# A change to a kernel

A Trainium2 kernel in raw Bass. Each change is traced through the code before it is run; then its result is given, and at the end why.

## The inputs

From the reference program:

~~~python
kernel_name = 'mk_prb_d2_jaxref_r8_09b2d6'
~~~

The reference program's inputs, by name, type and shape:

~~~text
L0_attn_x: float32 [8, 512, 128]
L0_attn_norm_w: float32 [128]
L0_attn_Wq: float32 [128, 128]
L0_attn_Wk: float32 [128, 128]
L0_attn_Wv: float32 [128, 128]
L0_attn_Wqf: float32 [8, 16]
L0_attn_Wkf: float32 [8, 16]
L0_attn_Wout: float32 [256, 128]
L0_ffn_w1_w: float32 [512, 128]
L0_ffn_w1_s: float32 [512]
L0_ffn_w2_w: float32 [512, 128]
L0_ffn_w2_s: float32 [512]
L0_ffn_h1_w: float32 [512, 512]
L0_ffn_h1_s: float32 [512]
L0_ffn_h2_w: float32 [512, 512]
L0_ffn_h2_s: float32 [512]
L0_ffn_w3_w: float32 [128, 512]
L0_ffn_w3_s: float32 [128]
L1_attn_Wq: float32 [128, 128]
L1_attn_bq: float32 [128]
L1_attn_Wk: float32 [128, 128]
L1_attn_bk: float32 [128]
L1_attn_Wv: float32 [128, 128]
L1_attn_bv: float32 [128]
L1_attn_Wo: float32 [128, 128]
L1_attn_bo: float32 [128]
L1_attn_ln_gamma: float32 [128]
L1_attn_ln_beta: float32 [128]
L1_ffn_Wg: float32 [8, 128]
L1_ffn_W1: float32 [8, 128, 512]
L1_ffn_b1: float32 [8, 512]
L1_ffn_W2: float32 [8, 512, 128]
L1_ffn_b2: float32 [8, 128]
~~~

## The kernel

This version passes the check below. Parts that the changes do not touch are left out, as marked.

~~~python
from contextlib import ExitStack
import math
import concourse.bass as bass
from concourse import mybir
F32 = mybir.dt.float32
F32R = mybir.dt.float32r
BF16 = mybir.dt.bfloat16
I32 = mybir.dt.int32
U32 = mybir.dt.uint32
ALU = mybir.AluOpType
ACT = mybir.ActivationFunctionType
AX_X = mybir.AxisListType.X
P = 128
NB, T = 8, 512
FIRST, LAST = 0, NB - 1
NT = T // P
H, D = 16, 8
G, HG = 4, 4
ROWS = 32
FC = 4
E = 8
WIN = 64
WQ = P + WIN
LIN, CAUSAL, SLIDE = range(3)
# ... lines 25 to 30 left out
PROBS = 1280
SLIDE_AT = {j: WQ * j for j in range(NT)}
SLIDE_N = {j: min(WQ, T - P * j) for j in range(NT)}
SLOTS = 4
# ... lines 35 to 49 left out
def tri_units(tag):
    return [f"{tag}{u}" for p in range(H // 2) for u in (f"{2 * p}a", f"{2 * p}b", f"{2 * p + 1}a", f"{2 * p + 1}b", f"_{p}")]
def slide_units(tag):
    return [f"{tag}{h}{u}" for h in range(H) for u in "ab"]
GROUP = 10
PAIRS = G * GROUP
LIN_UNITS, CMAX_UNITS, CAUSAL_UNITS = tri_units("lin"), tri_units("cmax"), tri_units("causal")
# ... lines 57 to 59 left out
def maxima(before):
    sliding = [("smax", n) for n in range(len(SMAX_UNITS))]
    return sliding[:AHEAD] + [("cmax", n) for n in range(PAIRS)] + sliding[AHEAD:] if before else sliding
# ... lines 63 to 67 left out
    return 8 if before else 0
def turned_by(d):
    return {AHEAD + HALF + 2: 0, AHEAD + PAIRS + 2: 1}.get(d)
# ... lines 71 to 77 stand in the diff
    units, a = [], 0
    def score(a):
        n = a % PAIRS
# ... lines 81 to 85 left out
    for d, (kind, n) in enumerate(maxima(before)):
        while a < scores_by(before, d):
            units += score(a)
            a += 1
# ... lines 90 to 96 stand in the diff
        a += 1
    return units
def slide_order(before, this, after):
# ... lines 100 to 106 stand in the diff
        units += [f"cols{CAUSAL}"] if n == 13 and before else []
        units += [f"{which}{c}" for c in range(FC) for which in ("gate", "up")] if n == GATES_AT and after else []
        units += ["mixed_causal"] if n == 18 and before else []
# ... lines 110 to 117 stand in the diff
    units += ["h2_0"] if after else []
    units += ["mixed_first"] if this else []
    units += ["h2_1"] if after else []
    units += ["h2_2"] if after else []
    units += ["hT2", "k2", "q2", "xnT2", "v2", "logits"] if this else []
    units += ["h2_3"] if after else []
# ... lines 124 to 128 left out
def tail_order():
    units = ["prefix"]
    def score(n):
        return [CAUSAL_UNITS[n]] + ([f"rows{CAUSAL}_{CAUSAL_TURN[n]}"] if n in CAUSAL_TURN else [])
    for n in range(PAIRS):
        units += [CMAX_UNITS[n]] + (["gatesT"] if n == 15 else []) + (["causal_max0"] if n == HALF else [])
# ... lines 135 to 141 left out
BANKS = 7
def units_of(before, this, after):
    if this:
        return pairs_order(before) + slide_order(before, this, after) + dense_order(this, after)
    return tail_order() if before else slide_order(before, this, after) + dense_order(this, after)
UNITS = {part: units_of(*has) for part, has in PARTS.items()}
# ... lines 148 to 158 stand in the diff
    return place
PLACE = {part: places_of(part, units) for part, units in UNITS.items()}
def units_in(part, bank):
    return sum(at == bank for at, _ in PLACE[part].values())
# ... lines 163 to 168 left out
SHAPES = {
    "x": (NB, T, P), "wq": (P, P), "wqT": (P, P), "wk": (P, P), "wv": (P, P), "wqfT": (16, P), "wkfT": (16, P),
    "wout": (2, P, P), "norm_w": (P, 1),
    "w1T": (P, T), "w2T": (P, T), "h1T": (T, T), "h2T": (T, T), "w3T": (T, P),
# ... lines 173 to 177 left out
    "slot_q": (H, D, T), "slot_k": (H, D, T),
}
def build(nc, dram, out):
    with ExitStack() as ctx:
# ... lines 182 to 185 left out
        wq, wk, wv, wqm = (sb(n, [P, P]) for n in ("wq_s", "wk_s", "wv_s", "wqm_s"))
# ... lines 187 to 189 left out
        with ExitStack() as later:
            h1T, h2T = sb("h1T_high", [P, FC, T], F32R, later), sb("h2T_high", [P, FC, T], F32R, later)
        h1T_whole, h2T_whole = sb("h1T_s", [P, FC, T]), sb("h2T_s", [P, FC, T])
# ... lines 193 to 204 left out
        x_in, xa, xs, xn, hrow = (sb(n, [P, NT, P]) for n in ("x_in", "xa", "xs", "xn", "hrow"))
        xnT, hT = sb("xnT_s", [P, T]), sb("hT_s", [P, T])
        bn, mv, pw, rs = sb("bn", [P, NT, 6]), sb("mv", [P, NT, 2]), sb("pw", [P, 2, NT]), sb("rs", [P, 2, NT])
        Q2 = sb("Q2", [P, G, T], F32R)
        with ExitStack() as aside:
            K2b = sb("K2", [P, H, T], F32R, aside)
        whole_b = sb("whole_b", [P, H, T])[:, H // 2:H // 2 + FC, :]
        V1, V2 = (sb(n, [P, NT, G // 2, HG, 3 * (D + 1)]) for n in ("V1", "V2"))
        with ExitStack() as aside:
            high = sb("probs_high", [P, SLOTS, 2 * PROBS], F32R, aside)
# ... lines 215 to 225 left out
        gatesT = sb("gatesT_s", [P, T])
# ... lines 227 to 234 left out
        with ExitStack() as early:
            Q1, QM, K1 = sb("Q1", [P, G, T], F32R, early), sb("QM", [P, G, T], F32R, early), sb("K1", [P, H, T], F32R, early)
# ... lines 237 to 239 left out
        high_a, high_b = ([high[:, n + c // 2, LOW + T * (c % 2):LOW + T * (c % 2 + 1)] for c in range(FC)] for n in (0, 2))
        hidden_c = [probs[:, 2 + c // 3, T * (c % 3):T * (c % 3 + 1)] for c in range(FC)]
        spare = sb("spare", [P, T // 2])
        masked = [x.bitcast(BF16)[:, T * n:T * (n + 1)]
                  for x, parts in ((hT[:, :], 2), (xnT[:, :], 2), (hrow[:, :, :].rearrange("p t n -> p (t n)"), 2), (spare[:, :], 1)) for n in range(parts)]
        HALVES = {"k1": slice(0, H // 2), "k2": slice(H // 2, H)}
        low_a, low_h1 = [K1[:, c, :] for c in range(FC)], K1[:, FC:2 * FC, :]
        low_b, low_h2 = [K2b[:, H // 2 + c, :] for c in range(FC)], K2b[:, H // 2 + FC:H, :]
        whole_a = W2[:, 0:FC, :, :].rearrange("p e c n -> p e (c n)")
        work = h2T_whole[:, 2:FC, :].rearrange("p c t -> p (c t)")
        late = h1T_whole[:, :, :].rearrange("p c t -> p (c t)")
# ... lines 251 to 254 left out
        tile_hidden = [h2T_whole[:, n, :] for n in range(2)]
# ... lines 256 to 259 left out
        bank = [pb(f"bank{i}") for i in range(BANKS)]
        heads = pb("heads")
        scratch = {n: nc.dram_tensor(f"slots_of_{n}", (H, ROWS, T), F32, kind="Internal").ap() for n in ("q1", "k1", "qm1", "q2", "k2")}
        low_of = {n: nc.dram_tensor(f"low_of_{n}", (P, FC, T), F32, kind="Internal").ap() for n in ("h1", "h2")}
        sorted_rows = nc.dram_tensor("sorted_rows", (K2 * REGION, ROW), F32, kind="Internal").ap()
        counts = {
            "setup_weights": 0, "first_weights": 0, "gate_weights": 0, "masks_ready": 0, "h1_weights": 0, "h2_weights": 0, "later_weights": 0, "expert_weights": 0, "w3_scaled": 0,
            "cleared": 0, "halves_set": 0, "slots_set": 0, "slots2_set": 0, "keys1_cleared": 0, "keys2_cleared": 0, "setup_pe": 0, "setup_dve": 0, "setup_done": 0,
# ... lines 268 to 272 left out
            "slots_q1": 16, "slots_k1": PLACED, "slots_qm1": 16, "slots_q2": 16, "slots_k2": PLACED, "placed_c": 2 * PLACED, "placed_s": PLACED,
            "masked0": H // 2, "masked1": H // 2, "masked2": H // 2, "slide_edge": H // 2, "slide_middle": H // 2,
# ... lines 275 to 281 stand in the diff
        for n in range(XB):
            counts[f"tile_loaded{n}"] = 0
        for n in range(OB):
            counts[f"tile_added{n}"] = 0
        for n in range(BANKS):
            counts[f"full{n}"] = counts[f"taken{n}"] = 0
        S = {name: ctx.enter_context(nc.semaphore(name)) for name in counts}
# ... lines 289 to 291 left out
        def in_bank(run, unit):
            part, b = run
            at, n = PLACE[part][unit]
            n += units_before(part, at)
            if part == "steady":
                each = units_in(part, at)
# ... lines 298 to 322 left out
        slots_to = {"q1": Q1, "qm1": QM, "k1": K1, "q2": Q2, "k2": K2b}
        @block.sync
        def _(sp):
            sp.dma_start(x_in[:, :, :], x_v[0]).then_inc(S["x_loaded"], 16)
# ... lines 327 to 329 left out
            first_loads = [(norm_w[:, :], dram["norm_w"]), (wq[:, :], dram["wq"]), (wk[:, :], dram["wk"]), (wv[:, :], dram["wv"])]
# ... lines 331 to 364 left out
            def fetch(name, groups=slice(0, G), sem="slots", restored=False):
# ... lines 366 to 373 left out
            def save_low(name, low, made):
                sp.wait_ge(S["low_made"], made)
                sp.dma_start(low_of[name], low.bitcast(F32)).then_inc(S[f"low_saved_{name}"], 16)
            def load_low(name, low):
                sp.wait_ge(S[f"low_saved_{name}"], 16)
                sp.dma_start(low.bitcast(F32), low_of[name]).then_inc(S[f"low_{name}"], 16)
# ... lines 380 to 401 left out
            def load_x(after_norm_of, which):
# ... lines 403 to 405 left out
                sp.dma_start(x_in[:, :, :], x_v[which]).then_inc(S["x_loaded"], 16)
            def body(run, before, this, after):
# ... lines 408 to 418 left out
                if this and after:
                    sp.wait_ge(taken_sem(run, SLIDE_UNITS[GATES_AT]), taken_at(run, SLIDE_UNITS[GATES_AT]))
# ... lines 421 to 510 left out
        def _(pe):
# ... lines 512 to 525 left out
            def project_rows(run, unit, x, w, n=P):
                to = to_bank(run, unit)
                for t in range(NT):
                    mm = pe.matmul(to[:, t * n:(t + 1) * n], x[:, t * P:(t + 1) * P], w, start=True, stop=True)
                mm.then_inc(full_sem(run, unit), 1)
# ... lines 531 to 536 left out
            def dense_low(run, unit, layer, c, terms=range(3 * FC)):
                w, w_low, x, x_low = layer
                to = bank_of(run, unit) if terms[0] else to_bank(run, unit)
                for n in terms:
                    left, right = ((w, x), (w_low, x), (w, x_low))[n // FC]
                    mm = pe.matmul(to[:, :], left[:, n % FC, c * P:(c + 1) * P], right[n % FC], start=(n == 0), stop=(n == 3 * FC - 1))
                if terms[-1] == 3 * FC - 1:
                    mm.then_inc(full_sem(run, unit), 1)
# ... lines 545 to 582 left out
            def weigh(sequence, kind, g, other=None):
                V = V2 if kind == CAUSAL else V1
                if kind == SLIDE:
                    pe.wait_ge(S["slide_middle"], due("slide_middle", sequence, 2 * g + 2))
                    pe.wait_ge(S["slide_edge"], due("slide_edge", sequence, 2 * g + 2))
                else:
                    pe.wait_ge(S[f"masked{kind}"], due(f"masked{kind}", sequence, 2 * g + 2))
                if g == 2:
                    pe.wait_ge(S[f"heads_copied{kind}"], due(f"heads_copied{kind}", sequence, 1))
                elif g == 0 and other:
                    pe.wait_ge(S[f"heads_copied{other[0]}"], due(f"heads_copied{other[0]}", other[1], G // 2))
                starts, widths, head = (SLIDE_AT, SLIDE_N, NT * WQ) if kind == SLIDE else (TRI_AT, TRI_N, PROBS)
                first, n = (2 * (D + 1), D + 1) if g % 2 else (0, 2 * (D + 1))
                for j in range(NT):
                    for i in range(HG):
                        at = head * (i % 2) + starts[j]
                        mm = pe.matmul(heads[ROWS * i:ROWS * i + n, P * j:P * j + widths[j]],
                                       V[:, j, g // 2, i, first:first + n], slot_of(kind, 2 * g + i // 2)[:, at:at + widths[j]],
                                       start=(j == 0 and g % 2 == 0), stop=(j == NT - 1), skip_group_check=True)
                mm.then_inc(S[f"heads_out{kind}"], 1)
# ... lines 603 to 642 left out
            def prefix(run, now):
# ... lines 644 to 647 left out
                for t in range(NT):
                    at = (t + 1) * K2 * E
                    mm = pe.matmul(to[:, at:width].rearrange("p (t n) -> p t n", n=K2 * E), ones[:, :],
                                   picks[:, t, :].unsqueeze(1).to_broadcast([P, NT - t, K2 * E]), start=False, stop=t == NT - 1, skip_group_check=True)
                mm.then_inc(full_sem(run, "prefix"), 1)
            def turn_gates(run, sequence):
                pe.wait_ge(S["gated"], due("gated", sequence, 1))
                turn(run, "gatesT", lambda t: gates[:, t, :], rows=E)
            def pairs_stage(run, before):
                _, b = run
                now, previous = (b, 0), (b, -1)
                def linear(n):
                    tri_scores(run, LIN_UNITS, K1, QM, n)
                    if n in LIN_WEIGH:
                        weigh(now, LIN, LIN_WEIGH[n], (SLIDE, previous) if before else None)
                    if n in LIN_TURN:
                        turn_heads(run, now, LIN, LIN_TURN[n])
                def beside_causal(n):
                    if before:
                        causal(run, previous, n)
                    if n == 7:
                        weigh(now, LIN, 3)
# ... lines 670 to 673 left out
                    if before and n in CAUSAL_WEIGH:
                        weigh(previous, CAUSAL, CAUSAL_WEIGH[n], (LIN, now))
# ... lines 676 to 683 left out
                for d, (kind, n) in enumerate(maxima(before)):
# ... lines 685 to 693 left out
                    if (kind, n) == ("cmax", 0):
                        pe.wait_ge(S["slots_k2"], due("slots_k2", previous, PLACED))
                        pe.wait_ge(S["slots_q2"], due("slots_q2", previous, 16))
                    if (kind, n) == ("cmax", HALF):
                        pe.wait_ge(S["upper_k2"], due("upper_k2", previous, PLACED))
# ... lines 699 to 705 stand in the diff
                while a < 2 * PAIRS:
                    beside_causal(a - PAIRS)
                    a += 1
            def slide_stage(run, before, this, after):
# ... lines 710 to 713 left out
                for n in range(len(SLIDE_UNITS)):
                    if this:
                        slide_scores(run, n)
# ... lines 717 to 722 stand in the diff
                        weigh(previous, CAUSAL, 3)
                    if n == 8 and after:
                        wait_taken(run, "hT1")
                        project(run, "q1", wq[:, :], hT[:, :])
                        project(run, "k1", wk[:, :], hT[:, :])
                    if n == 10 and before:
                        turn_heads(run, previous, CAUSAL, 1)
                    if n == 10 and after:
                        if not this:
                            pe.wait_ge(S["setup_done"], 1)
                        project(run, "qm1", wqm[:, :], hT[:, :])
                    if n in SLIDE_WEIGH and this:
                        weigh(now, SLIDE, SLIDE_WEIGH[n], (CAUSAL, previous) if before else (LIN, now))
                    if n == 13 and before:
                        turn_attn(run, CAUSAL)
                    if n == GATES_AT and after:
                        wait_taken(run, "xnT1")
                        if not this:
                            pe.wait_ge(S["gate_weights"], 16 * GATE_LOADS)
                        for c in range(FC):
                            project(run, f"gate{c}", w1T[:, c * P:(c + 1) * P], xnT[:, :])
                            project(run, f"up{c}", w2T[:, c * P:(c + 1) * P], xnT[:, :])
                    if n == 18 and before:
                        mix_causal(run)
                    if n in SLIDE_TURN and this:
                        turn_heads(run, now, SLIDE, SLIDE_TURN[n])
            def first_dense(run):
# ... lines 750 to 752 left out
                whole = h1T_whole, h2T_whole
                dense(run, "h1_0", whole[0], hidden_a, 0)
                dense(run, "h1_1", whole[0], hidden_a, 1)
                project_rows(run, "v1", hT, wv[:, :])
                dense(run, "h1_2", whole[0], hidden_a, 2)
                dense(run, "h1_3", whole[0], hidden_a, 3)
# ... lines 759 to 763 left out
            def dense_stage(run, after):
                part, b = run
                now = (b, 0)
                layer1, layer2 = (h1T, low_h1, high_a, low_a), (h2T, low_h2, high_b, low_b)
                if after:
                    if part == "first":
                        pe.wait_ge(S["whole_split"], 2)
# ... lines 771 to 783 stand in the diff
                    dense_low(run, "h1_3", layer1, 3)
                turn_attn(run, SLIDE)
                if after:
                    for c in range(FC):
                        pe.wait_ge(S["b_high"], due("b_high", now, c + 1))
                        dense_low(run, "h2_0", layer2, 0, range(c, c + 1))
                    if part != "first":
                        pe.wait_ge(S["low_h2"], due("low_h2", (b, -1), 16))
                    dense_low(run, "h2_0", layer2, 0, range(FC, 2 * FC))
                    pe.wait_ge(S["b_low"], due("b_low", now, FC))
                    dense_low(run, "h2_0", layer2, 0, range(2 * FC, 3 * FC))
# ... lines 795 to 814 stand in the diff
                project_rows(run, "v2", hT, wv1[:, :])
                wait_taken(run, "xnT2")
                project_rows(run, "logits", xnT, wgT[:, :], E)
                if after:
                    dense_low(run, "h2_3", layer2, 3)
                else:
                    run_tiles(QUERIED, ROUTED)
            def tail_stage(run):
# ... lines 823 to 840 left out
                for n in range(PAIRS):
                    causal(run, previous, n)
                    if n in CAUSAL_WEIGH:
                        weigh(previous, CAUSAL, CAUSAL_WEIGH[n], (SLIDE, previous))
# ... lines 845 to 847 left out
                weigh(previous, CAUSAL, 3)
# ... lines 849 to 876 left out
            def begin_tiles(run):
                for at in range(TAIL_BANKS, BANKS):
                    pe.wait_ge(S[f"taken{at}"], units_before("tail", at))
# ... lines 880 to 890 left out
            pe.matmul(bank[BANKS - 2][:, 0:P], wqfT, wkfT, start=True, stop=True).then_inc(S["setup_pe"], 1)
            pe.wait_ge(S["setup_dve"], 1)
            pe.matmul(bank[BANKS - 2][:, P:2 * P], wqT, bdm, start=True, stop=True).then_inc(S["setup_pe"], 1)
# ... lines 894 to 912 left out
        def _(act):
# ... lines 914 to 972 left out
            def slide_stage(run, before, this, after):
# ... lines 974 to 976 left out
                for n in range(len(SLIDE_UNITS)):
                    if this:
                        p, at = n // 4, NT * WQ * (n % 4 // 2) + 2 * WQ * (n % 2)
# ... lines 980 to 982 left out
                    if n == 4 and after:
                        evacuate(run, "hT1", hT[:, :], ACT.Identity, scale=norm_w[:, 0:1]).then_inc(taken_sem(run, "hT1"), 1)
# ... lines 985 to 994 left out
                    if GATES_AT + 3 <= n < GATES_AT + 3 + FC and this and after:
                        c = n - GATES_AT - 3
                        act.wait_ge(taken_sem(run, f"up{c}"), taken_at(run, f"up{c}"))
                        act.activation(high_a[c], whole_a[:, c, :], ACT.Identity).then_inc(S["a_high"], 1)
            def dense_stage(run, this, after):
                part, b = run
                now = (b, 0)
                if after:
# ... lines 1003 to 1005 left out
                    if part == "first":
                        act.wait_ge(S["whole_split"], 2)
                    for c in range(FC):
                        if this:
                            evacuate(run, f"h1_{c}", high_b[c], ACT.Gelu, scale=sh1[:, c:c + 1]).then_inc(S["b_high"], 1)
# ... lines 1011 to 1018 left out
                if this:
                    evacuate(run, "hT2", hT[:, :], ACT.Identity, scale=gamma[:, 0:1], bias=beta[:, 0:1]).then_inc(taken_sem(run, "hT2"), 1)
# ... lines 1021 to 1026 left out
                    high, low = parts_of["q2"]
                    act.wait_ge(S["hi_q2"], due("hi_q2", now, 1))
                    for s in (0, 1):
                        act.dma_start(view[s], high.bitcast(F32)).then_inc(S["sent_q2"], 16)
# ... lines 1031 to 1033 left out
                    act.dma_start(view[2], low.bitcast(F32)).then_inc(S["sent_q2"], 16)
                    if not after:
                        run_tiles(MIXED, ROUTED)
                if after:
# ... lines 1038 to 1040 left out
                    act.wait_ge(taken_sem(run, "h2_3"), taken_at(run, "h2_3"))
                    act.sem_inc(S["hidden_ready"], 1)
# ... lines 1043 to 1058 left out
            for dst, src, sem in ((sh1[:, :], dram["sh1"], "h1_weights"), (h1T_whole[:, :, :], dram["h1T"].rearrange("(c p) n -> p c n", p=P), "h1_weights"),
# ... lines 1060 to 1081 left out
        def _(pool):
# ... lines 1083 to 1093 left out
            def mask_slide(run, p):
                last_unit = SLIDE_UNITS[4 * p + 3]
                pool.wait_ge(taken_sem(run, last_unit), taken_at(run, last_unit))
                tiles = slot_of(SLIDE, p)[:, 0:2 * NT * WQ].rearrange("p (n c) -> p n c", c=WQ)
# ... lines 1098 to 1102 left out
            def power(sequence, nth):
                pool.wait_ge(S[f"stats{nth}"], due(f"stats{nth}", sequence, 1))
                for n in (1, 0):
                    pool.tensor_tensor(rs[:, n, :], pw[:, n, :], half_neg[:, :], ALU.pow).then_inc(S[f"powered{nth}"], 1)
            def add_input(sequence):
                pool.wait_ge(S["xn1"], due("xn1", sequence, 1))
                pool.tensor_tensor(xa[:, :, :], x_in[:, :, :], xn[:, :, :], ALU.add).then_inc(S["xa_ready"], 1)
# ... lines 1110 to 1118 left out
            def send_row(now, n):
                if n == 0:
                    pool.wait_ge(S["gates_filled"], due("gates_filled", now, 1))
                    pool.wait_ge(S["placed"], due("placed", now, 1))
                pool.indirect_dma_start(out=sorted_rows, out_offset=bass.IndirectOffsetOnAxis(ap=slot_i[:, n:n + 1], axis=0),
                                        in_=rows[:, n // K2, n % K2, :], in_offset=None).then_inc(S["rows_sent"], 16)
# ... lines 1125 to 1135 left out
                                        in_=tile_out[:, i % OB, :], in_offset=None, bounds_check=NB * T - 1, oob_is_err=False,
                                        compute_op=ALU.add).then_inc(S[f"tile_added{i % OB}"], 16)
            def clear(keys, blocks):
# ... lines 1139 to 1175 stand in the diff
                        add_input(nxt)
                if after:
                    pool.wait_ge(full_sem(run, "h1_3"), full_at(run, "h1_3"))
                    clear(K1, HALVES["k1"]).then_inc(S["keys1_restored"], 1)
# ... lines 1180 to 1191 left out
                if after:
                    pool.wait_ge(full_sem(run, "h2_3"), full_at(run, "h2_3"))
                    clear(K2b, HALVES["k2"]).then_inc(S["keys2_restored"], 1)
# ... lines 1195 to 1222 left out
            pool.memset(K1[:, H // 2:H, :].bitcast(F32), 0.0).then_inc(S["keys1_cleared"], 1)
# ... lines 1224 to 1231 left out
            pool.memset(gatesT[:, :], 0.0).then_inc(S["cleared"], 1)
            set_routing()
# ... lines 1234 to 1240 stand in the diff
                body(("steady", b), *PARTS["steady"])
            body(("last", LAST), *PARTS["last"])
            gated = tiles_by(9) + 1
            for i in range(QUERIED, AT_MAXIMA):
                add_tile(i)
                if gated <= i < gated + NT * K2:
                    send_row((LAST, 0), i - gated)
            for p in range(H // 2):
# ... lines 1249 to 1252 left out
        def _(dve):
# ... lines 1254 to 1256 left out
            def stats(sequence, nth, src, eps_inner):
                for t in range(NT):
                    last = dve.bn_stats(bn[:, t, :], src[:, t, :])
                lap(f"norm{nth}_laps", sequence, 1, last)
                for t in range(NT):
                    last = dve.bn_aggr(mv[:, t, :], bn[:, t, :])
                lap(f"norm{nth}_laps", sequence, 2, last)
                dve.tensor_scalar(pw[:, 0, :], mv[:, :, 1], EPS_LN, None, ALU.add)
                dve.tensor_scalar(pw[:, 1, :], mv[:, :, 1], 1.0 + eps_inner, eps_inner * EPS_LN, ALU.mult, ALU.add)\
                    .then_inc(S[f"stats{nth}"], 1)
            def normalize(sequence, nth, src):
                for n, to, name in ((1, hrow, "hrow"), (0, xn, "xn")):
                    dve.wait_ge(S[f"powered{nth}"], due(f"powered{nth}", sequence, 2 - n))
                    for t in range(NT):
                        last = dve.tensor_scalar(to[:, t, :], src[:, t, :], mv[:, t, 0:1], rs[:, n, t:t + 1], ALU.subtract, ALU.mult)
                    last.then_inc(S[f"{name}{nth}"], 1)
            def first_stats(sequence):
                dve.wait_ge(S["x_loaded"], due("x_loaded", sequence, 16))
                stats(sequence, 1, x_in, EPS_RMS)
            def take(run, unit, to, view=lambda x: x[:, :]):
                dve.wait_ge(full_sem(run, unit), full_at(run, unit))
                dve.tensor_copy(to, view(bank_of(run, unit))).then_inc(taken_sem(run, unit), 1)
            def split_lo(run, sequence, name, bias=None):
                high, low = parts_of[name]
                dve.wait_ge(S[f"hi_{name}"], due(f"hi_{name}", sequence, 1))
                if bias is None:
                    ins = dve.tensor_tensor(low, bank_of(run, name)[:, :], high.bitcast(F32), ALU.subtract)
                else:
                    ins = dve.scalar_tensor_tensor(out=low, in0=bank_of(run, name)[:, :], scalar=bias, in1=high.bitcast(F32),
                                                   op0=ALU.add, op1=ALU.subtract)
                ins.then_inc(taken_sem(run, name), 1)
            def take_v1(run):
                dve.wait_ge(full_sem(run, "v1"), full_at(run, "v1"))
                to, heads_in = V1.rearrange("p t a i c -> p (t a) i c"), bank_of(run, "v1")[:, :].rearrange("p (n b i d) -> p n b i d", b=2, i=HG, d=D)
                for b in range(2):
                    first = (D + 1) * (b + 1)
                    last = dve.tensor_copy(to[:, :, :, first:first + D], heads_in[:, :, b])
                last.then_inc(taken_sem(run, "v1"), 1)
# ... lines 1295 to 1352 left out
            def mask_middle(run, p):
                last_unit = SLIDE_UNITS[4 * p + 3]
                dve.wait_ge(taken_sem(run, last_unit), taken_at(run, last_unit))
                middle = slot_of(SLIDE, p)[:, 0:2 * NT * WQ].rearrange("p (n c) -> p n c", c=WQ)[:, :, WIN:P]
                dve.tensor_tensor(middle, middle, slide_top[:, :].unsqueeze(1).to_broadcast([P, 2 * NT, WIN]), ALU.min).then_inc(S["slide_middle"], 1)
# ... lines 1358 to 1375 left out
            def place_rows(run, now):
# ... lines 1377 to 1385 left out
                dve.sem_inc(S["placed"], 1)
            def weigh_experts(now):
                wide, flat = by_expert(place[:, :, :]), by_expert(picks[:, 0:NT, :])
                dve.wait_ge(S["exped"], due("exped", now, 1))
                lap("choice_laps", now, 10, dve.scalar_tensor_tensor(out=exs[:, :, :], in0=rank[:, :, :], scalar=1.5, in1=ex[:, :, :], op0=ALU.is_lt, op1=ALU.mult))
                lap("choice_laps", now, 11, dve.tensor_reduce(gsum[:, :], exs[:, :, :], AX_X, ALU.add))
                lap("choice_laps", now, 12, dve.reciprocal(rsum[:, :], gsum[:, :]))
                dve.tensor_tensor(gates[:, :, :], exs[:, :, :], rsum[:, :].unsqueeze(2).to_broadcast([P, NT, E]), ALU.mult).then_inc(S["gated"], 1)
                dve.wait_ge(S["gated"], due("gated", now, 1))
                lap("choice_laps", now, 13, dve.tensor_tensor(wide, flat, gates[:, :, :].unsqueeze(2).to_broadcast([P, NT, K2, E]), ALU.mult))
                dve.tensor_reduce(rows[:, :, :, P], wide, AX_X, ALU.add).then_inc(S["gates_filled"], 1)
# ... lines 1397 to 1400 left out
            at, views = 0, []
# ... lines 1402 to 1430 left out
            def list_full(part):
# ... lines 1432 to 1440 left out
                if part == 2:
# ... lines 1442 to 1447 left out
                    dve.sem_inc(S["lists_ready"], 1)
            def list_rest(part):
# ... lines 1450 to 1458 left out
                if part == 2:
# ... lines 1460 to 1469 left out
                    dve.sem_inc(S["lists_ready"], 1)
# ... lines 1471 to 1493 left out
            def low_gate(now, c):
                dve.wait_ge(S["a_high"], due("a_high", now, c + 1))
                dve.tensor_tensor(low_a[c], whole_a[:, c, :], high_a[c].bitcast(F32), ALU.subtract).then_inc(S["a_low"], 1)
            def low_hidden(run, now, c):
                dve.wait_ge(S["b_high"], due("b_high", now, c + 1))
                dve.wait_ge(taken_sem(run, f"h1_{c}"), taken_at(run, f"h1_{c}"))
                dve.tensor_tensor(low_b[c], whole_b[:, c, :], high_b[c].bitcast(F32), ALU.subtract).then_inc(S["b_low"], 1)
            def take_gates(run):
                take(run, "gatesT", gatesT[0:E, :], lambda x: x[0:E, :])
            def pairs_stage(run, before, after):
                _, b = run
                now, previous = (b, 0), (b, -1)
                def beside_scores(a):
                    n = a % PAIRS
                    if a in LIN_TURN:
# ... lines 1509 to 1514 stand in the diff
                        divide_rows(run, previous, CAUSAL, CAUSAL_TURN[n])
                    if a == PAIRS + turned_at(before):
# ... lines 1517 to 1520 left out
                for d, (kind, n) in enumerate(maxima(before)):
# ... lines 1522 to 1524 left out
                    if d == third_at(before):
                        dve.wait_ge(S["xa_ready"], due("xa_ready", now, 1))
                        dve.wait_ge(full_sem(run, "third_layer"), full_at(run, "third_layer"))
# ... lines 1528 to 1539 stand in the diff
                while a < 2 * PAIRS:
                    beside_scores(a)
                    a += 1
# ... lines 1543 to 1555 stand in the diff
                    if n == 12 and before:
                        divide_rows(run, previous, CAUSAL, 1)
                    if n == 12 and after:
                        split_lo(run, nxt, "qm1")
                    if n == 15 and before:
                        take(run, f"cols{CAUSAL}", attnT[:, CAUSAL, :])
                    if n == 22 and this:
                        copy_heads(now, SLIDE, 0)
# ... lines 1564 to 1577 stand in the diff
                    mask_middle(run, H // 2 - 1)
            def dense_stage(run, this, after):
                _, b = run
                now, nxt = (b, 0), (b, 1)
                low = this and after
                if this:
                    if low:
                        low_hidden(run, now, 0)
                    copy_heads(now, SLIDE, 1)
                if after:
                    take_v1(run)
                if this:
                    if low:
                        low_hidden(run, now, 1)
                    divide_rows(run, now, SLIDE, 1)
                    if low:
                        low_hidden(run, now, 2)
                    take(run, f"cols{SLIDE}", attnT[:, SLIDE, :])
                    if low:
# ... lines 1597 to 1601 left out
                    dve.sem_inc(S["x1_ready"], 1)
# ... lines 1603 to 1609 left out
                    normalize(now, 2, x1)
# ... lines 1611 to 1616 left out
                    take(run, "xnT2", xnT[:, :])
                    take_v2(run)
                    take(run, "logits", lg[:, :, :], lambda x: x[:, 0:NT * E].rearrange("p (t e) -> p t e", e=E))
# ... lines 1620 to 1623 left out
            def tail_stage(run):
# ... lines 1625 to 1628 left out
                for n in range(PAIRS):
                    causal_max(run, n)
                    if n == 9:
                        weigh_experts(previous)
# ... lines 1633 to 1665 left out
            dve.tensor_tensor(bdm, bank[BANKS - 2][:, 0:P], blocks, ALU.mult).then_inc(S["setup_dve"], 1)
            normalize((0, 0), 1, x_in)
            dve.wait_ge(S["setup_pe"], 2)
            dve.tensor_copy(wqm[:, :], bank[BANKS - 2][:, P:2 * P]).then_inc(S["setup_done"], 1)
            dve.memset(K1[:, 0:H // 2, :].bitcast(F32), 0.0).then_inc(S["keys1_cleared"], 1)
# ... lines 1671 to 1690 left out
def lay_out(i):
# ... lines 1692 to 1694 left out
    def chunks(a):
# ... lines 1696 to 1701 left out
    return {
        "x": c(i["L0_attn_x"]), "wq": c(i["L0_attn_Wq"]), "wqT": c(np.transpose(i["L0_attn_Wq"])), "wk": c(i["L0_attn_Wk"]),
        "wv": c(i["L0_attn_Wv"]), "wqfT": c(np.tile(np.transpose(i["L0_attn_Wqf"]), (1, H))),
# ... lines 1705 to 1729 left out
~~~

## The check

Each version is built for the chip and then run in the instruction-level simulator with its race detector on. The run must end, and the outputs must be finite and agree with the reference within bounds. A version can fail by a data race, a semaphore race, a deadlock, NaN or inf, wrong values, a read of memory that it has not written, or a refusal by the build. The simulator fills memory that was never written with NaN and refuses most reads of bytes that still belong to an earlier tile.

## Change 1, to the kernel above

~~~diff
--- before.py
+++ after.py
@@ -71,7 +71,7 @@
 LIN_WEIGH, LIN_TURN = {16: 0, 26: 1, 36: 2}, {33: 0}
 CAUSAL_WEIGH, CAUSAL_TURN = {16: 0, 26: 1, 36: 2}, {33: 0}
 GATES_AT = len(SLIDE_UNITS) // 2 - 1
-SLIDE_WEIGH, SLIDE_TURN = {12: 0, 20: 1, 30: 2}, {25: 0}
+SLIDE_WEIGH, SLIDE_TURN = {12: 0, 20: 1}, {25: 0}
 def turned_at(before):
     return 31 if before else 0
 def pairs_order(before):
@@ -90,7 +90,7 @@
         units += ["third_layer"] if d == third_at(before) else []
         units += [(SMAX_UNITS if kind == "smax" else CMAX_UNITS)[n]]
         units += ["prefix"] if d == 5 and before else []
-        units += ["gatesT"] if (kind, n) == ("cmax", 7) else []
+        units += ["gatesT"] if (kind, n) == ("cmax", 14) else []
         units += [f"causal_max{turned_by(d)}"] if before and turned_by(d) is not None else []
     while a < 2 * PAIRS:
         units += score(a)
@@ -100,7 +100,8 @@
     units = []
     for n in range(len(SLIDE_UNITS)):
         units += [SLIDE_UNITS[n]] if this else []
-        units += ["hT1", "xnT1"] if n == 4 and after else []
+        units += ["hT1"] if n == 4 and after else []
+        units += ["xnT1"] if n == 7 and after else []
         units += ["q1", "k1"] if n == 8 and after else []
         units += [f"rows{CAUSAL}_1"] if n == 10 and before else []
         units += ["qm1"] if n == 10 and after else []
@@ -110,8 +111,8 @@
         units += [f"rows{SLIDE}_{SLIDE_TURN[n]}"] if n in SLIDE_TURN and this else []
     return units
 def dense_order(this, after):
-    units = ["h1_0"] if after else []
-    units += ["h1_1", "v1", "h1_2"] if after else []
+    units = (["h1_0", "v1"] if this else ["h1_0"]) if after else []
+    units += (["h1_1", "h1_2"] if this else ["h1_1", "v1", "h1_2"]) if after else []
     units += [f"rows{SLIDE}_1"] if this else []
     units += ["h1_3"] if after else []
     units += [f"cols{SLIDE}"] if this else []
@@ -148,11 +149,12 @@
 TAIL_BANKS = 3
 def places_of(part, units):
     at, done, place, ring = 0, [0] * BANKS, {}, BANKS
-    passed = "hT1" if units[0] == "hT1" else "h1_1" if "h1_1" in units else None
+    over = -len(units) % BANKS
+    passed = {"hT1": over} if units[0] == "hT1" else dict.fromkeys(("h1_1", "h1_2", "h1_3", "h2_0", "h2_1", "h2_2")[:over], 1) if "h1_1" in units else {}
     for unit in units:
         if part == "tail" or (part, unit) == ("last", f"rows{SLIDE}_1"):
             ring = TAIL_BANKS
-        at += -len(units) % BANKS if unit == passed else 0
+        at += passed.get(unit, 0)
         place[unit] = at % ring, done[at % ring]
         done[at % ring] += 1
         at += 1
@@ -275,7 +277,7 @@
             "heads_out0": G, "heads_out1": G, "heads_out2": G, "heads_copied0": G // 2, "heads_copied1": G // 2, "heads_copied2": G // 2,
             "x1_ready": 1, "shifted": 1, "exped": 1, "gated": 1, "picked": 1, "placed": 1, "rows_filled": 2, "gates_filled": 1,
             "token_laps": 1, "hidden_ready": 1, "third_added": 1, "rows_sent": NT * K2 * 16,
-            "low_made": 0, "whole_split": 0, "split_laps": 0, "low_saved_h1": 0, "low_saved_h2": 0, "a_high": FC, "a_low": FC, "b_high": FC, "b_low": FC, "low_h1": 16, "low_h2": 16,
+            "low_made": 0, "whole_split": 0, "high_copied": 0, "low_saved_h1": 0, "low_saved_h2": 0, "a_high": FC, "a_low": FC, "b_high": FC, "b_low": FC, "low_h1": 16, "low_h2": 16,
             "keys1_restored": 1, "keys2_restored": 1, "upper_k1": PLACED, "upper_k2": PLACED, "placed_last": 0, "upper_q2": 0, "routing_set": 0, "after_sent": 0, "pads_sent": 0, "pads_counted": 0, "list_laps": 0, "lists_ready": 0,
             "tile_staged": 0, "tile_turned": 0, "tile_xT_ready": 0, "tile_hidden_full": 0, "tile_gelu": 0, "tile_out_full": 0, "tile_weighed": 0,
         }
@@ -699,7 +701,7 @@
                     slide_max(run, n) if kind == "smax" else causal_max(run, n)
                     if d == 5 and before:
                         prefix(run, previous)
-                    if (kind, n) == ("cmax", 7):
+                    if (kind, n) == ("cmax", 14):
                         turn_gates(run, previous)
                     if before and turned_by(d) is not None:
                         turn_causal_max(run, turned_by(d))
@@ -717,6 +719,7 @@
                     if n == 4 and after:
                         pe.wait_ge(S["hrow1"], due("hrow1", nxt, 1))
                         turn(run, "hT1", lambda t: hrow[:, t, :])
+                    if n == 7 and after:
                         pe.wait_ge(S["xn1"], due("xn1", nxt, 1))
                         turn(run, "xnT1", lambda t: xn[:, t, :])
                     if n == 6 and before:
@@ -771,13 +774,14 @@
                     pe.wait_ge(S["low_h1"], due("low_h1", now, 16))
                     pe.wait_ge(S["a_high"], due("a_high", now, FC))
                     dense_low(run, "h1_0", layer1, 0, range(2 * FC))
+                    project_rows(run, "v1", hT, wv[:, :])
                     pe.wait_ge(S["a_low"], due("a_low", now, FC))
                     dense_low(run, "h1_0", layer1, 0, range(2 * FC, 3 * FC))
+                weigh(now, SLIDE, 2)
                 if after:
                     dense_low(run, "h1_1", layer1, 1)
                 weigh(now, SLIDE, 3)
                 if after:
-                    project_rows(run, "v1", hT, wv[:, :])
                     dense_low(run, "h1_2", layer1, 2)
                 turn_heads(run, now, SLIDE, 1)
                 if after:
@@ -795,20 +799,18 @@
                 mix_first(run)
                 if after:
                     dense_low(run, "h2_1", layer2, 1)
-                    dense_low(run, "h2_2", layer2, 2, range(6))
+                    dense_low(run, "h2_2", layer2, 2, range(9))
                 else:
                     begin_tiles(run)
                     run_tiles(0, MIXED)
                 pe.wait_ge(S["hrow2"], due("hrow2", now, 1))
                 turn(run, "hT2", lambda t: hrow[:, t, :])
                 if after:
-                    dense_low(run, "h2_2", layer2, 2, range(6, 9))
+                    dense_low(run, "h2_2", layer2, 2, range(9, 3 * FC))
                 wait_taken(run, "hT2")
                 project(run, "k2", wk1[:, :], hT[:, :])
                 project(run, "q2", wq1[:, :], hT[:, :])
-                if after:
-                    dense_low(run, "h2_2", layer2, 2, range(9, 3 * FC))
-                else:
+                if not after:
                     run_tiles(MIXED, QUERIED)
                 pe.wait_ge(S["xn2"], due("xn2", now, 1))
                 turn(run, "xnT2", lambda t: xn[:, t, :])
@@ -1139,37 +1141,54 @@
                 for n in range(blocks.start, blocks.stop):
                     last = pool.memset(keys[:, n, :].bitcast(F32), 0.0)
                 return last
-            def split_weights(nth, w, to, high, low, last):
+            def wait_whole(last):
                 opening = ("opening", -1)
                 pool.wait_ge(full_sem(opening, last), full_at(opening, last))
+            def copy_high(nth, w, high):
                 for c in range(FC):
                     last = pool.tensor_copy(high[:, c, :], w[:, c, :])
-                last.then_inc(S["split_laps"], 1)
-                pool.wait_ge(S["split_laps"], 2 * nth - 1)
-                for c in range(FC):
+                last.then_inc(S["high_copied"], 1)
+                pool.wait_ge(S["high_copied"], nth)
+            def subtract_high(w, high, low, chunks):
+                for c in chunks:
                     last = pool.tensor_tensor(low[:, c, :], w[:, c, :], high[:, c, :].bitcast(F32), ALU.subtract)
-                last.then_inc(S["low_made"], 1)
+                return last
+            def put_high(nth, to, high):
                 pool.wait_ge(S["low_made"], nth)
                 for c in range(FC):
                     last = pool.tensor_copy(to[:, c, :], high[:, c, :].bitcast(F32))
                 last.then_inc(S["whole_split"], 1)
-                pool.sem_inc(S["split_laps"], 1)
+            def beside_masks(p):
+                high = K2b[:, H // 2:H // 2 + FC, :]
+                if p == 0:
+                    wait_whole("h2_3")
+                    copy_high(2, h2T_whole, high)
+                if p == 2:
+                    subtract_high(h2T_whole, high, low_h2, range(3))
+                if p == 4:
+                    subtract_high(h2T_whole, high, low_h2, range(3, FC)).then_inc(S["low_made"], 1)
+                    put_high(2, h2T, high)
+                if p == 5:
+                    pool.wait_ge(S["low_saved_h1"], 16)
+                    clear(K2b, slice(0, FC))
+                if p == 6:
+                    clear(K2b, slice(FC, H // 2)).then_inc(S["keys2_cleared"], 1)
             def body(run, before, this, after):
                 _, b = run
                 now, nxt, previous = (b, 0), (b, 1), (b, -1)
                 for p in range(H // 2):
                     mask_tri(run, now, LIN, LIN_UNITS, p)
-                    if before:
-                        send_row(previous, p)
+                    if before and p >= 2:
+                        send_row(previous, p - 2)
+                    if not before:
+                        beside_masks(p)
                 for p in range(H // 2):
                     if p == 7 and after:
                         power(nxt, 1)
                     if before:
                         mask_tri(run, previous, CAUSAL, CAUSAL_UNITS, p)
-                if not before:
-                    split_weights(2, h2T_whole, h2T, K2b[:, H // 2:H // 2 + FC, :], low_h2, "h2_3")
-                    pool.wait_ge(S["low_saved_h1"], 16)
-                    clear(K2b, slice(0, H // 2)).then_inc(S["keys2_cleared"], 1)
+                        if p < 2:
+                            send_row(previous, H // 2 - 2 + p)
                 for p in range(H // 2):
                     mask_slide(run, p)
                     if p == 1 and after:
@@ -1234,7 +1253,10 @@
             pool.wait_ge(S["later_weights"], 16 * LATER_LOADS)
             pool.tensor_tensor(w3T[:, :, :], w3T[:, :, :], s3.unsqueeze(1).to_broadcast([P, FC, P]), ALU.mult).then_inc(S["w3_scaled"], 1)
             send_after()
-            split_weights(1, h1T_whole, h1T, K2b[:, 0:FC, :], K2b[:, FC:2 * FC, :], "h1_3")
+            wait_whole("h1_3")
+            copy_high(1, h1T_whole, K2b[:, 0:FC, :])
+            subtract_high(h1T_whole, K2b[:, 0:FC, :], K2b[:, FC:2 * FC, :], range(FC)).then_inc(S["low_made"], 1)
+            put_high(1, h1T, K2b[:, 0:FC, :])
             pool.wait_ge(S["masks_ready"], 1)
             body(("first", FIRST), *PARTS["first"])
             for b in range(1, LAST):
@@ -1509,6 +1531,8 @@
                         divide_rows(run, now, LIN, LIN_TURN[a])
                     if a == PAIRS + 15:
                         divide_rows(run, now, LIN, 1)
+                        if not before:
+                            normalize((b, 1), 1, x_in)
                     if a == PAIRS + 21:
                         take(run, f"cols{LIN}", attnT[:, LIN, :])
                     if a >= PAIRS and n in CAUSAL_TURN and before:
@@ -1528,12 +1552,12 @@
                         dve.sem_inc(S["third_added"], 1)
                         dve.tensor_tensor(xs[:, :, :], bank_of(run, "third_layer")[:, :].rearrange("p (t n) -> p t n", n=P), xa[:, :, :], ALU.add)\
                             .then_inc(taken_sem(run, "third_layer"), 1)
-                        if before:
-                            weigh_experts(previous)
                     slide_max(run, n) if kind == "smax" else causal_max(run, n)
                     if d == 5 and before:
                         place_rows(run, previous)
-                    if (kind, n) == ("cmax", 7):
+                    if (kind, n) == ("cmax", 4):
+                        weigh_experts(previous)
+                    if (kind, n) == ("cmax", 14):
                         take_gates(run)
                     if before and turned_by(d) is not None:
                         negate_max(run, f"causal_max{turned_by(d)}", mrow_c[turned_by(d)])
@@ -1543,13 +1567,13 @@
             def slide_stage(run, before, this, after):
                 _, b = run
                 now, nxt, previous = (b, 0), (b, 1), (b, -1)
-                if after and this:
+                if before and after:
                     normalize(nxt, 1, x_in)
                 for n in range(len(SLIDE_UNITS)):
-                    if n == 6 and after:
-                        take(run, "xnT1", xnT[:, :])
                     if n == 8 and before:
                         copy_heads(previous, CAUSAL, 1)
+                    if n == 8 and after:
+                        take(run, "xnT1", xnT[:, :])
                     if n == 9 and after:
                         split_lo(run, nxt, "q1")
                         split_lo(run, nxt, "k1")
@@ -1564,14 +1588,14 @@
                     if GATES_AT < n <= GATES_AT + FC and after:
                         c = n - GATES_AT - 1
                         gate(run, c, whole_a[:, c, :] if this else hidden_a[c])
+                    if n % 4 == 2 and n > 2 and this:
+                        mask_middle(run, n // 4 - 1)
                     if n == 26 and this:
                         divide_rows(run, now, SLIDE, 0)
                     if n == 19 and before:
                         add_mixed(run, previous)
-                    if n % 4 == 2 and n > 2 and this:
-                        mask_middle(run, n // 4 - 1)
-                    if GATES_AT + 12 <= n < GATES_AT + 12 + FC and this and after:
-                        low_gate(now, n - GATES_AT - 12)
+                    if GATES_AT + 10 <= n < GATES_AT + 10 + FC and this and after:
+                        low_gate(now, n - GATES_AT - 10)
                     if n in LISTED and not after:
                         list_full(LISTED[n])
                 if this:
~~~

### Trace

1. The diff, hunk by hunk.
 - `SLIDE_WEIGH` loses `30: 2`. `gatesT` moves from cmax 7 to cmax 14 in the unit list, on PE and on DVE.
 - Unit `xnT1` moves from slide n=4 to n=7 (PE), and its DVE take moves from n=6 to n=8.
 - `dense_order`: `v1` comes right after `h1_0` when `this`. `places_of` spreads the padding over several units.
 - Semaphore `split_laps` becomes `high_copied`.
 - PE `dense_stage`: `v1` goes inside the open `h1_0` group, `weigh(now, SLIDE, 2)` is added, and the `h2_2` terms are regrouped.
 - Pool: `split_weights` is cut up and run through `beside_masks`, and `send_row` is delayed by two.
 - DVE: `normalize` for "first" moves to a == PAIRS+15, `weigh_experts` to cmax 4, `mask_middle` earlier within a trip, `low_gate` from n=27 to n=25.

2. Unit order against issue order. With `this`, the list gives h1_0, v1, h1_1, h1_2, rows, h1_3. PE issues h1_0 (terms 0..7), v1, h1_0 (terms 8..11), h1_1, h1_2, turn_heads, h1_3, so they match. Opening keeps h1_0, h1_1, v1, h1_2, which is what `first_dense` issues. `xnT1` falls after slide score 7 and before slide score 8 and q1, in both list and PE. `gatesT` at cmax 14 sits after the maximum in both. `tail_order` has its own n == 15 and is untouched.

3. Banks. `over = -len(units) % 7` lies in 0..6, and the tuple has six names. Each of the first `over` names adds 1, so `at` ends on a multiple of 7 as before. Opening still begins with `hT1`, so it takes `over` at once. "last" has no `h1_1` and the dictionary is empty; "tail" also. `done` is counted per bank, so a skipped bank loses no count. Do the open h1_0 group and v1 share a bank? No padded name lies between them, so they occupy consecutive places and differ modulo 7. The Trainium skill says a zero region covers only the output's own 2 KiB bank on the quadrants written, so v1's start leaves h1_0's bits set.

4. v1 early. It reads `hT`, which PE already waited for at n=8 (`wait_taken(run, "hT1")`). Its bank comes from `to_bank`; in a seven-place ring the former occupant is slide score 26, which needs nothing from v1. DVE still runs `take_v1` after `copy_heads(now, SLIDE, 1)`, so V1 is not overwritten before weigh 3 ends. v1 holds its bank longer; the next user of it is at most seven places on, and with skips possibly fewer units later, but still after h1_1, h1_2, the rows unit and h1_3. Weigh 3 is issued ahead of those last three, so DVE's copy can proceed and no cycle appears.

5. `weigh(now, SLIDE, 2)` now sits in `dense_stage`, outside `if after`, so "last" also runs it, before weigh 3. It waits for `slide_middle` 6 (masks p=0..5). DVE gives p=5 at n=26 (`n // 4 - 1` = 5). It waits for `heads_copied2`, given at n=22. Do ACT or DVE need weigh 2 earlier in the slide stage? Four slots mean pairs 6 and 7 follow pairs 2 and 3, which weigh 1 releases at n=20. `copy_heads(SLIDE, 0)` needs only weighs 0 and 1. `high_a` is in slots 0 and 1 from column LOW. A slide slot uses 2*4*192 = 1536 columns of 2560, leaving 1024 = 2*T. LOW's definition is left out; the writes by ACT at n=18..21 are unchanged, and pairs 4 and 5 were already live then, so the longer life only matters if the ranges overlap, which two T-wide chunks after 1536 would avoid.

6. h2_2: `range(9)` starts with 0 and takes `to_bank`; it ends at 8 without an increment. `range(9, 12)` uses `bank_of` and ends at 11 with the increment. One increment in all. `b_low` FC was already awaited for h2_0.

7. xnT1: PE waits `xn1` at n=7; DVE takes at n=8 after `copy_heads(previous, CAUSAL, 1)`, whose weigh 3 PE issues at n=6. Does PE need xnT before that? `wait_taken(run, "xnT1")` is at n=15. No cycle.

8. Pool's split. p=0 waits for opening h2_3 and copies `high`, increments `high_copied` to 2 and waits for 2; setup's copy made it 1 and waited for 1. p=2 subtracts chunks 0..2, p=4 chunk 3, raising `low_made` to 2. `put_high(2)` waits for that, then overwrites h2T (in place over `h2T_whole`). Each Pool read of `high` follows a completed wait. The p=2 chunks carry no increment of their own: does SP read them too soon? The increment is on chunk 3, later on the same engine; the Trainium skill calls the ScalarE, VectorE and GpSimdE queues strict FIFO and GPSIMD strict FIFO per Q7 core, and completion needs all eight cores. Covered.

9. K2b clears. Slots 0..3 and 4..7 held h1's high and low. p=5 waits `low_saved_h1` before clearing; the high half was read by Pool itself in `put_high(1)`, and Pool's wait for `high_copied` 2 at p=0 covers that read. `keys2_cleared` rises once, after p=6. Could SP be stuck ahead of `save_low("h1")`? Its place is left out. The passing code already needed that save before `mask_slide`, hence before weigh 0 at n=12, so the save cannot follow SP's wait on `GATES_AT`. Now LIN masks 6 and 7 depend on it as well, a narrower demand that cannot be fully checked.

10. `normalize((b, 1), 1, x_in)` in "first". It needs `powered1`, which Pool gives after the eight LIN masks. Those need LIN scores, all issued before a = PAIRS, and the copies of step 8. DVE has by then divided rows LIN 1, which needed weigh 3 and mask 7, so only Pool's `power` remains. The stats must come earlier; the lines after `if a == PAIRS + turned_at(before)` are left out, and `turned_at(False)` is 0. `slide_stage` shows no first_stats, so a place before +15 fits. xn is overwritten: its reader `add_input` on Pool is covered by DVE's wait on `xa_ready` at the third layer. xn's reader on PE, opening xnT1, and hrow's reader, opening hT1, are long past. "steady" normalizes in `slide_stage` under `before and after`; opening under neither, from setup. Each sequence is normalized once.

11. `send_row`: p=2..7 send rows 0..5, and p=0,1 of the causal loop send 6 and 7: eight rows, 8*16 = `rows_sent`. Row 0 waits `gates_filled`, now from cmax 4. Is there a cycle? Pool stops after mask 2, so `masked0` stays at 3; PE weigh LIN 0 (a=16) needs 2, weigh LIN 1 (a=26) needs 4. So cmax 4 must be issued before a=26. `scores_by` is left out. Causal scores start at a=40 and need causal_max0 at d = AHEAD+HALF+2, well after cmax 4, so at a rate near one score per maximum cmax 4 comes before a=26. Two masks of slack match the later gating.

12. `weigh_experts` at cmax 4: cmax exists only with `before`, so the dropped guard is harmless. It overwrites `place` after `place_rows` at d=5, given AHEAD above 1. PE's `turn_gates` at cmax 14 waits `gated`, ten maxima later. `low_gate` at n=25..28 waits on ACT's n=18..21; its target K1 slots 0..3 have no LIN readers left.

13. No fault follows from the printed lines. The riskiest change is Pool's new waits among LIN masks; `if before and p >= 2` with weigh 1 at n=26 closes one, and the unseen SP order and `scores_by` leave some deadlock risk. The forecast is a pass.

Verdict before the run: it passes the check (chance of passing: 80 in 100).

### Result

The version passed the check. It also gave the right result on a Trainium2 chip.

## Why change 1 passed

A near version failed with a data race:

~~~text
RaceCondition: Single-core race (core 0)
WRITE(V1) without proper synchronization with prior op READ(V1) which is PE instruction #414, but this WRITE is only synchronized with PE instructions through #409.
Prior Instruction I-2707 :  PE Matmult wait:S[heads_copied2]>=1 out=[dt.float32@heads_set:[[512, 18], [1, 192]]] in=[dt.float32@probs_set:[[10240, 128], [1, 192]], dt.float32@V1_set+108:[[864, 128], [1, 18]]] start_tensor_calc=True stop_tensor_calc=False tile_size=(128, 32) tile_position=(0, 0) 
Current Instruction I-16492 : DVE TensorCopy wait:S[full5]>=21 out=[dt.float32@V1_set+9:[[864, 128], [27, 32], [1, 8]]] in=[dt.float32@bank5_set:[[512, 128], [64, 8], [1, 32]]] 
~~~

From that version to this one:

~~~diff
--- before.py
+++ after.py
@@ -150,9 +150,10 @@
 def places_of(part, units):
     at, done, place, ring = 0, [0] * BANKS, {}, BANKS
-    passed = "hT1" if units[0] == "hT1" else "h1_1" if "h1_1" in units else None
+    over = -len(units) % BANKS
+    passed = {"hT1": over} if units[0] == "hT1" else dict.fromkeys(("h1_1", "h1_2", "h1_3", "h2_0", "h2_1", "h2_2")[:over], 1) if "h1_1" in units else {}
     for unit in units:
         if part == "tail" or (part, unit) == ("last", f"rows{SLIDE}_1"):
             ring = TAIL_BANKS
-        at += -len(units) % BANKS if unit == passed else 0
+        at += passed.get(unit, 0)
         place[unit] = at % ring, done[at % ring]
         done[at % ring] += 1
@@ -1604,10 +1605,10 @@
                 now, nxt = (b, 0), (b, 1)
                 low = this and after
-                if after:
-                    take_v1(run)
                 if this:
                     if low:
                         low_hidden(run, now, 0)
                     copy_heads(now, SLIDE, 1)
+                if after:
+                    take_v1(run)
                 if this:
                     if low:
~~~

The easiest break is V1. The change makes PE issue `project_rows(run, "v1", hT, wv[:, :])` inside `h1_0`, ahead of `weigh(now, SLIDE, 2)` and `weigh(now, SLIDE, 3)`, which still read the old V1. In the kernel before the change v1 came after weigh 3, so v1's full count, raised in PE program order, also covered those reads. Now it covers neither. What protects them is DVE order: `copy_heads(now, SLIDE, 1)` stands before `take_v1(run)`. Its body is left out; `heads_out2` likely holds it until weigh 3 is done.

The near version ran `take_v1(run)` first. Its message names the pair: I-16492, the DVE copy into `V1_set+9` after `full5`>=21, against I-2707, a PE read of `V1_set+108` that waits `heads_copied2`>=1. That wait and offset (1*4*27 = 108) identify the first matmul of weigh 2. The sync reaches #409 and the read is #414: likely v1's last matmul, then four `h1_0` terms (8 to 11), then weigh 2. The write's 27-step runs cover columns 9 to 16 of each group, inside the 18 read.

The deciding rule comes from the message: a full count covers PE only through the matmul that raises it.

The trace in hindsight. The forecast was right. Step 4 decided it: "take_v1 after copy_heads(now, SLIDE, 1)" is exactly the order that the near version lacked, though the body of `copy_heads` is left out, and step 13 ranked Pool's waits above it.

Step 4 also says the next user of v1's bank is "still after h1_1, h1_2, the rows unit and h1_3". With `over` of 3 or more, those four land 2, 4, 5 and 7 places on, so `h1_3` itself takes v1's bank. It still cannot cycle, since weigh 3 is issued before `h1_3`.

Steps 5 (LOW), 9 (SP order), 10 (place of the stats) and 11 (`scores_by`, AHEAD) rested on left-out lines. The pass settles their doubts for the simulated run.

To carry over. When a producer matmul is moved ahead of matmuls that read the old contents of the buffer its result will replace, check that the engine copying the result waits for those readers too, because the producer's own count no longer covers them.
